# A change to a kernel

A Trainium2 kernel in raw Bass. Each change is traced through the code before it is run; then its result is given, and at the end why.

## The inputs

From the reference program:

~~~python
kernel_name = 'mk_early_fusion_embed_d1_tok_img1024_r4_b71e93'
~~~

The reference program's inputs, by name, type and shape:

~~~text
x: float32 [64, 3, 64, 64]
x_txt: int32 [64, 128]
L0_tok_W: float32 [256, 768]
L0_txt_emb0: float32 [5000, 256]
L0_txt_emb1: float32 [5000, 64]
L0_txt_emb2: float32 [40000, 16]
L0_txt_emb3: float32 [217735, 4]
L0_txt_W0: float32 [256, 256]
L0_txt_W1: float32 [256, 64]
L0_txt_W2: float32 [256, 16]
L0_txt_W3: float32 [256, 4]
L0_attn_W_in: float32 [256, 256]
L0_attn_W_router: float32 [4, 256]
L0_attn_W_kv: float32 [256, 256]
L0_attn_W_beta: float32 [128, 256]
L0_attn_b_beta: float32 [4, 32]
L0_attn_W_q: float32 [32, 256]
L0_attn_W_out: float32 [256, 32]
L0_ffn_gate_w: float32 [8, 256]
L0_ffn_down_w: float32 [8, 64, 256]
L0_ffn_down_b: float32 [8, 64]
L0_ffn_up_w: float32 [8, 256, 64]
L0_ffn_up_b: float32 [8, 256]
~~~

## The kernel

This version passes the check below. Parts that the changes do not touch are left out, as marked.

~~~python
from contextlib import ExitStack
import concourse.bass as bass
from concourse import mybir
P = 128
ALU = mybir.AluOpType
ACT = mybir.ActivationFunctionType
AX = mybir.AxisListType
# ... lines 8 to 18 stand in the diff
    DK = D // P
    NS = w_out.shape[1 - 1] // 4
    NP = w_proj.shape[2]
    TG = GT // B
    NT = GT // P
    NG = T // TG
    TG_TXT = TXT_TILES // NT
    TILES = NG * NT
    NB = P // NS
    KO, VO, BO, QO = 0, P, 2 * P, 3 * P
    OPW = 3 * P + NS
    LO = OPW
    SLOTS = B // NB
    UA = 2 * NB
    XM = 4
    E = up_b.shape[0]
    C = w_down.shape[3]
    ROWS = [e.shape[0] for e in embs]
    WID = [e.shape[1] for e in embs]
    NE = len(embs)
    COL = [sum(WID[:i]) for i in range(NE + 1)]
    XW = COL[NE]
    LOW = [sum(ROWS[:i]) for i in range(NE)]
    XS = 4
# ... lines 43 to 48 stand in the diff
    route_d = nc.dram_tensor("route_dram", [NB, TILES, NB, 2, 2, SLOTS], F32).ap()
    gate_d = nc.dram_tensor("gate_dram", [B, T + 1, P], F32).ap()
    sq_d = nc.dram_tensor("sq_dram", [B, T + 1, P], F32).ap()
    topi = nc.dram_tensor("top_index_dram", [B, 2], U32).ap()
    with ExitStack() as whole:
        def sb(ctx, name, shape, dt=F32):
            return ctx.enter_context(nc.sbuf_tensor(name, shape, dt))
        def sem(name):
            return whole.enter_context(nc.semaphore(name))
        ps = whole.enter_context(nc.psum_tensor("ps", [P, 8, 512], F32))
        EARLY = IG * FK * GT
        held = sb(whole, "held", [P, EARLY + TILES * D])
        early = held[:, 0:EARLY]
        H = held[:, EARLY:EARLY + TILES * D].rearrange("p (k d) -> p k d", d=D)
        sm = sb(whole, "sm", [P, TILES, NB])
# ... lines 64 to 75 stand in the diff
        eps_t = sb(whole, "eps_t", [P, 1])
        wout_sb, wout_in = sb(whole, "wout_sb", [P, D]), sem("wout_in")
        sq = early[:, 0:2 * UNIT].rearrange("p (u j f) -> p u j f", u=2, j=NT)
        gate = sb(whole, "gate", [P, 2, NT, P])
        sq_in = [sem(f"sq_in{u}") for u in range(2)]
        def load_gated(sp, g, u):
            for tp in range(2):
                for dst, src in ((sq, sq_d), (gate, gate_d)):
                    sp.dma_start(dst[B * tp:B * tp + B, u],
# ... lines 85 to 93 stand in the diff
        KT = early[:, KT_AT:EARLY].rearrange("p (g n v t s) -> p g n v t s", v=2, g=5, n=NB, t=TG)
# ... lines 95 to 103 stand in the diff
                             keyT_d[g, :, :, ds(b * TG, TG)].rearrange("n j t s -> j n (t s)")).then_inc(ops_in[v], 16)
                sp.dma_start(KT[NS * g:NS * g + NS, NB, g, v].rearrange("p t s -> p (t s)"),
                             qT_d[g, :, ds(b * TG, TG)].rearrange("j t s -> j (t s)")).then_inc(ops_in[v], 16)
        def load_key_rows(sp, b, v, quadrants):
            for c in quadrants:
                for g in range(NB):
                    p0 = 32 * c + NB * g
                    sp.dma_start(KV[p0:p0 + NB, v, :, :, NS * g:NS * g + NS].rearrange("p t x f -> p (t x) f"),
                                 kvb_d[2 * g + c // 2, ds(b * TG, TG), :, KO:KO + P].rearrange(
                                     "t (x k) (n j) -> k n (t x) j", k=2, n=NB)[c % 2]).then_inc(ops_in[v], 16)
        def load_value_rows(sp, b, v):
            for k in range(2):
# ... lines 116 to 125 stand in the diff
            wtxt_sb = sb(ctx, "wtxt_sb", [P, 3, D])
            win_sb = sb(ctx, "win_sb", [P, DK, D])
            wproj_sb = sb(ctx, "wproj_sb", [P, DK, NP])
            bb_sb = sb(ctx, "bb_sb", [P, P])
            idx_sb = sb(ctx, "idx_sb", [P, TXT_TILES], I32)
            idx_f = sb(ctx, "idx_f", [P, TXT_TILES])
            below = sb(ctx, "below", [P, TXT_TILES])
            rel = sb(ctx, "rel", [P, NE, TXT_TILES], I32)
            rel_g = sb(ctx, "rel_g", [P, XS, NE, NT], I32)
            xcat = sb(ctx, "xcat", [P, XS, NT, XW])
            xcatT = sb(ctx, "xcatT", [P, NT, 3, P])
            stats = sb(ctx, "stats", [P, NT, 6])
            mv = sb(ctx, "mv", [P, NT, 2])
            std = sb(ctx, "std", [P, NT])
            rstd = sb(ctx, "rstd", [P, NT])
# ... lines 141 to 146 stand in the diff
            opb = sb(ctx, "opb", [P, 2, NT, OPW])
            kT = sb(ctx, "kT", [P, 2, NB, TG, SLOTS])
            qT = sb(ctx, "qT", [NS, 2, NB, TG, SLOTS])
            router_lg = sb(ctx, "router_lg", [P, TILES, NB])
            mx = sb(ctx, "mx", [P, TILES])
            ex, rank, cmp = (xcat[:, u].rearrange("p j w -> p (j w)")[:, 0:TILES * 4].rearrange("p (k n) -> p k n", n=4)
                             for u in range(3))
# ... lines 154 to 160 left out
            patch_in = [sem(f"patch_in{g}") for g in range(IG)]
            masks_step, masks_ready = sem("masks_step"), sem("masks_ready")
            idx_step, rel_ready = sem("idx_step"), sem("rel_ready")
            patch_h = sem("patch_h")
            xcat_clear, rel_staged = sem("xcat_clear"), sem("rel_staged")
            gathered = [sem(f"gathered{u}") for u in range(XS)]
            xcatT_ps, xcatT_ready = sem("xcatT_ps"), primed["xcatT_ready"]
            h_ps, h_ready = primed["h_ps"], sem("h_ready")
            stats_ready, mv_ready, std_ready, rstd_ready = (sem("stats_ready"), sem("mv_ready"),
                                                            sem("std_ready"), sem("rstd_ready"))
            xn_ready, xnT_ps, xnT_ready = sem("xn_ready"), primed["xnT_ps"], sem("xnT_ready")
            p1_ps, sg_ready, xpT_ready = primed["p1_ps"], sem("sg_ready"), primed["xpT_ready"]
            p2_ps, p2_read_act, kn_ready = primed["p2_ps"], primed["p2_read_act"], primed["kn_ready"]
            knorm_ready, knorm_step = sem("knorm_ready"), sem("knorm_step")
# ... lines 175 to 180 stand in the diff
            STORES = 16 * 2 * NT
            def store(sp, n, u):
                sp.wait_ge(kn_ready, n + 1 + PRIMED)
                sp.wait_ge(opb_ready, n + 1 + PRIMED)
                for j in range(NT):
                    for tp in range(2):
                        sp.dma_start(kvb_d[:, ds(n * TG + (2 * j + tp), 1)].rearrange("q o s f -> q (o s) f"),
                                     opb[B * tp:B * tp + B, u, j, 0:3 * P]).then_inc(opb_stored[u], 16)
            def store_columns(sp, n, u):
                sp.wait_ge(kqT_read, n + 1 + PRIMED)
                sp.dma_start(keyT_d[:, :, :, ds(n * TG, TG)].rearrange("g n j t s -> (n j) g (t s)"),
# ... lines 192 to 197 stand in the diff
                             kvb_d[:, ds(n * TG, TG), :, BO:BO + P].rearrange("q t s f -> q (t s) f")).then_inc(
                                 compacted, 16)
            with nc.Block() as block:
                @block.sync
                def _(sp):
                    sp.dma_start(idx_sb[:], idx).then_inc(idx_in, 16)
                    sp.dma_start(wtok_sb[:], wtok).then_inc(wtok_in, 16)
                    for g in range(IG):
# ... lines 206 to 209 left out
                    sp.dma_start(wproj_sb[:], w_proj).then_inc(weights_in, 16)
                    sp.dma_start(bb_sb[:], b_beta).then_inc(weights_in, 16)
                    sp.dma_start(consts_sb[:], consts).then_inc(consts_in, 16)
                    store(sp, 0, 0)
                    store_columns(sp, 0, 0)
                    with sp.Fori(0, NG // 2 - 1) as i:
                        for u in range(2):
# ... lines 217 to 222 stand in the diff
                    sp.wait_ge(kt_clear, 1)
                    sp.wait_ge(kqT_stored[0], 16 * NG + PRIMED)
                    load_key_columns(sp, 0, 0)
                @block.gpsimd
                def _(pool):
                    nc.gpsimd.memset(ident[:], 0.0).then_inc(masks_step, 1)
                    nc.gpsimd.memset(fold[:], 0.0).then_inc(masks_step, 1)
# ... lines 230 to 238 left out
                    def gather(n, u):
                        pool.wait_ge(xcat_clear, n + 1)
                        pool.wait_ge(rel_staged, n + 1)
                        pool.sem_inc(turns_pool, 1)
# ... lines 243 to 251 left out
                    pool.wait_ge(patch_h, IG)
                    nc.gpsimd.memset(KT, 0.0).then_inc(kt_clear, 1)
                @block.vector
                def _(dve):
# ... lines 256 to 259 left out
                    for t in range(NE):
# ... lines 261 to 263 left out
                        nc.vector.scalar_tensor_tensor(rel[:, t, :], idx_f[:], float(LOW[t]), below[:],
                                                       ALU.subtract, ALU.add).then_inc(rel_ready, 1)
# ... lines 266 to 268 left out
                    def stage_rows(n, u):
                        nc.vector.tensor_copy(rel_g[:, u], rel[:, :, ds(n * NT, NT)]).then_inc(rel_staged, 1)
                    for u in range(XS):
                        stage_rows(u, u)
                    nc.vector.memset(KV[:, 0], 0.0).then_inc(kv_clear, 1)
                    for u in range(1, XS):
                        clear_slot(u)
                    def norm_stats(n):
                        dve.wait_ge(h_ready, n + 1)
                        dve.wait_ge(xn_ready, n)
                        dve.sem_inc(turns_dve, 1)
                        for j in range(NT):
                            nc.vector.bn_stats(stats[:, j, :], H[:, ds(n * NT + j, 1), :].rearrange(
                                "p o d -> p (o d)")).then_inc(stats_ready, 1)
                        dve.wait_ge(stats_ready, n * NT + NT)
                        dve.sem_inc(turns_dve, 1)
# ... lines 285 to 287 left out
                    def norm_apply(n):
# ... lines 289 to 292 left out
                        for j in range(NT):
                            ins = nc.vector.tensor_scalar(
                                xn[:, j, :], H[:, ds(n * NT + j, 1), :].rearrange("p o d -> p (o d)"),
                                mv[:, j, 0:1], rstd[:, j:j + 1], ALU.subtract, ALU.mult)
                        ins.then_inc(xn_ready, 1)
                    def text_evacuate(n, j):
                        dve.wait_ge(xcatT_ps, n * NT + j + 1)
                        dve.wait_ge(h_ps, n + PRIMED)
                        nc.vector.tensor_copy(xcatT[:, j, 0:2, :], ps[:, 2 + j % 2, 0:2 * P].rearrange(
# ... lines 302 to 307 stand in the diff
                            text_evacuate(n, 1)
                        if not last:
                            norm_stats(n + 1)
# ... lines 311 to 316 stand in the diff
                        if not last:
                            norm_apply(n + 1)
                        if again:
                            stage_rows(n + XS, u)
                            clear_slot(u)
                        dve.wait_ge(ksq_ready, n + 1)
                        nc.vector.tensor_reduce(
# ... lines 324 to 326 left out
                        dve.wait_ge(opb_ready, n + PRIMED)
                        nc.vector.tensor_tensor(
                            beta_in[:], P2_PS[:, :, BO:BO + P], bb_sb[:].unsqueeze(1).to_broadcast([P, NT, P]),
                            ALU.add).then_inc(beta_in_ready, 1)
                        nc.vector.tensor_copy(router_lg[:, ds(n * NT, NT), :], P2_PS[:, :, LO:LO + NB])
                        dve.wait_ge(knorm_ready, n + 1)
                        nc.vector.tensor_scalar(knorm[:], knorm[:], 1e-6, None, ALU.add).then_inc(knorm_step, 1)
                        dve.wait_ge(knorm_step, 2 * n + 1)
                        nc.vector.reciprocal(knorm[:], knorm[:]).then_inc(knorm_step, 1)
                        dve.wait_ge(knorm_step, 2 * n + 2)
                        nc.vector.scalar_tensor_tensor(
# ... lines 338 to 343 stand in the diff
                        for u in range(XS):
# ... lines 345 to 350 stand in the diff
                        act.wait_ge(mv_ready, n + 1)
                        nc.scalar.activation(std[:], mv[:, :, 1], ACT.Sqrt, bias=eps_t[:]).then_inc(std_ready, 1)
                    def turned(n):
                        act.wait_ge(xnT_ps, n + 1 + PRIMED)
                        act.wait_ge(p1_ps, n + PRIMED)
                        nc.scalar.activation(xnT, XNT_PS, ACT.Copy).then_inc(xnT_ready, 1)
                    def group(n, u, text, last):
# ... lines 358 to 366 left out
                        nc.scalar.activation(opb[:, u, :, VO:VO + P], P2_PS[:, :, VO:VO + P], ACT.Copy)
                        nc.scalar.activation(opb[:, u, :, QO:QO + NS], P2_PS[:, :, QO:QO + NS],
# ... lines 369 to 375 left out
                        nc.scalar.activation(opb[:, u, :, BO:BO + P], beta_in[:], ACT.Sigmoid).then_inc(opb_ready, 1)
                        if text:
                            act.wait_ge(h_ps, n + 1 + PRIMED)
                            nc.scalar.activation(H[:, ds((n + IG) * NT, NT), :], H_PS, ACT.Copy).then_inc(h_ready, 1)
# ... lines 380 to 387 left out
                    act.dma_start(qT_d[:, :, 0, :].rearrange("g j s -> (g j) s"),
                                  KV[:, 0, 0, 0, 0:SLOTS]).then_inc(zero_filled, 16)
                    for g in range(IG):
                        act.wait_ge(patch_h, g + 1)
# ... lines 392 to 402 left out
                    for n in range(TG_TXT, NG):
                        group(n, n % 2, False, n == NG - 1)
                @block.tensor
                def _(pe):
                    pe.wait_ge(wtok_in, 16)
                    for g in range(IG):
                        pe.wait_ge(patch_in[g], 16)
                        for j in range(NT):
                            for k in range(FK):
                                mm = nc.tensor.matmul(ps[:, 4 * g + j // 2, (j % 2) * D:(j % 2) * D + D],
                                                      patch_sb[:, g, k, j * P:(j + 1) * P], wtok_sb[:, k, :],
                                                      start=(k == 0), stop=(k == FK - 1))
                        mm.then_inc(patch_h, 1)
# ... lines 416 to 444 left out
                    def group(n, u, text, text_after, last):
# ... lines 446 to 453 left out
                        if text:
                            text_transpose(n, 2, u)
                            text_transpose(n, 3, u)
                            pe.wait_ge(h_ready, n + IG)
# ... lines 458 to 475 left out
                        for j in range(NT):
                            nc.tensor.transpose(ps[:, 4, j * P:(j + 1) * P], opb[:, u % 2, j, KO:KO + P], ident[:])
                            mm = nc.tensor.transpose(ps[0:NS, 5, j * P:(j + 1) * P], opb[:, u % 2, j, QO:QO + NS],
# ... lines 479 to 485 left out
                    for n in range(TG_TXT - XS, NG):
                        group(n, n % XS, n < TG_TXT, n + 1 < TG_TXT, n == NG - 1)
# ... lines 488 to 491 left out
            def store_route(eng, tp):
                for k in range(3):
                    for h in range(2):
                        eng.wait_ge(routeT_ready, 2 * k + h + 1)
                        eng.dma_start(
                            route_d[:, CT * k:CT * k + CT, :, tp, h].rearrange("g k n s -> (k n) g s"),
                            routeT[0:NB * CT, k, h, B * tp:B * tp + B].rearrange("p (g s) -> p g s", g=NB)
                        ).then_inc(route_out, 16)
            with nc.Block() as block:
                @block.sync
                def _(sp):
                    store(sp, NG - 1, 1)
# ... lines 504 to 509 stand in the diff
                    sp.wait_ge(kqT_stored[1], 16 * NG + PRIMED)
                    sp.wait_ge(route_out, 16 * 12)
                @block.gpsimd
                def _(pool):
                    pool.wait_ge(p2_ps, NG + PRIMED)
                    nc.gpsimd.memset(KV[:, 1], 0.0).then_inc(kv_clear, 1)
# ... lines 516 to 521 left out
                def _(dve):
# ... lines 523 to 530 left out
                    nc.vector.tensor_tensor(ex, router_lg[:], per_tile(mx[:]),
                                            ALU.subtract).then_inc(logits_centred, 1)
                    link(nc.vector.memset(rank, 0.0))
                    for m in range(3):
# ... lines 535 to 539 left out
                        link(nc.vector.scalar_tensor_tensor(rank[:, :, m], rank[:, :, m], float(3 - m), tot[:],
                                                            ALU.add, ALU.subtract))
# ... lines 542 to 559 left out
                def _(pe):
                    pe.wait_ge(route_ready, 1)
                    pe.wait_ge(consts_in, 16)
                    for k in range(3):
                        nc.tensor.matmul(
                            ps[0:NB * CT, k, 0:P], rank[:, CT * k:CT * k + CT, :].rearrange("p t n -> p (t n)"),
                            by_place, start=True, stop=True).then_inc(route_ps, 1)
        with scan:
            S = sb(scan, "S", [P, SLOTS * P])
            keep = sb(scan, "keep", [P, SLOTS * P])
            decayed = sb(scan, "decayed", [P, 2, UNIT])
            brep = sb(scan, "brep", [P, 2, 2, 2 * UNIT])
            route = sb(scan, "route", [P, 2, TG // 2, NB, 2, 2, SLOTS])
            delta = sb(scan, "delta", [P, XM, TG, P])
            seen = sb(scan, "seen", [P, NT, P])
# ... lines 575 to 581 stand in the diff
            scaled_ready, keep_ready = sem("scaled_ready"), sem("keep_ready")
            route_in = [sem(f"route_in{v}") for v in range(2)]
            brep_in = [sem(f"brep_in{q}") for q in range(2)]
            BODY = 2 * TG
            BODIES = T // BODY
            def at(a, X):
                u = 2 * X + (1 - a if X == 0 else a)
                return slice(u * UNIT, u * UNIT + UNIT)
            def of_half(X):
                return slice(2 * X * UNIT, 2 * X * UNIT + 2 * UNIT)
# ... lines 592 to 599 left out
            BETA = ps[:, 4, :]
            def new_half(X):
                return ps[:, 5 + X:7 + X, :].rearrange("p k f -> p (k f)")
            def load_brep(eng, k, q):
                for g in range(NB):
                    eng.dma_start(
                        brep[NS * g:NS * g + NS, q],
                        beta_d[2 * g + 1:2 * g + 2, ds(k * 2, 2)].rearrange("o t s f -> o t (s f)").to_broadcast(
                            [NS, 2, 2 * UNIT])).then_inc(brep_in[q], 16)
# ... lines 609 to 614 stand in the diff
                                route[NS * g:NS * g + NS, v].rearrange("p k n t h s -> p (k n t h s)"),
                                route_d[ds(g, 1), ds(b * (TG // 2), TG // 2)].rearrange(
                                    "g k n t h s -> g (k n t h s)").to_broadcast([NS, 2 * TG * NB * SLOTS])).then_inc(
                                        route_in[v], 16)
                    def flush(w, q, steps):
                        for c in range(4):
                            sp.dma_start(
                                sq_d[:, ds(w * 4, steps)].rearrange("(g a x k) t f -> a k g x (t f)", a=2, x=XM, k=2)[
# ... lines 623 to 625 left out
                    def load_seen(b):
# ... lines 627 to 630 left out
                        for tp in range(2):
                            sp.dma_start(seen[B * tp:B * tp + B],
                                         sq_d[:, ds(b * TG, TG), :].rearrange("b (j tp) f -> tp b j f", tp=2)[tp]
                                         ).then_inc(seen_in, 16)
                    def store_gate(b):
                        sp.wait_ge(seen_ready, b + 1)
                        for tp in range(2):
                            sp.dma_start(gate_d[:, ds(b * TG, TG), :].rearrange("b (j tp) f -> tp b j f", tp=2)[tp],
                                         seen[B * tp:B * tp + B]).then_inc(gate_out, 16)
                    def batch(b, v, first, last):
                        for p in range(4):
# ... lines 642 to 646 left out
                                flush(b * 2 + p // 2, p // 2, 4)
                            if p == 0 and not first:
                                load_seen(b - 1)
                            if p == 2 and not first:
                                store_gate(b - 1)
                            if p == 0:
                                sp.wait_ge(state_ready, b * 32 + 4)
# ... lines 654 to 659 stand in the diff
                                                 qT_d[g, :, T, :]).then_inc(ops_in[1 - v], 16)
                            elif p == 1:
                                load_key_rows(sp, b + 1, 1 - v, (3,))
# ... lines 663 to 668 stand in the diff
                        batch(v, v, v == 0, False)
                    with sp.Fori(1, BODIES - 1) as i:
                        for v in range(2):
                            batch(i * 2 + v, v, False, False)
                    batch(T // TG - 2, 0, False, False)
                    batch(T // TG - 1, 1, False, True)
                    load_seen(T // TG - 1)
# ... lines 676 to 684 left out
                def _(pool):
                    def step(t, r, X):
                        pool.wait_ge(state_ready, t * 4 + (2 * X + 2))
                        nc.gpsimd.tensor_tensor(
                            decayed[:, X], S[:, at(1, X)],
                            brep[:, (r // 2) % 2, r % 2, X * UNIT:(X + 1) * UNIT], ALU.mult).then_inc(decayed_ready, 1)
# ... lines 691 to 737 left out
                def _(pe):
# ... lines 739 to 745 left out
                                    ps[32 * c:32 * c + 32, X, m * P:(m + 1) * P],
                                    key_columns(r // TG, r % TG, s), S[:, f0:f0 + P], start=False,
                                    stop=(m == 1))
                        mm.then_inc(r_ps, 1)
                    def seed_value(r, X):
                        nc.tensor.matmul(R[X], spread_v, KV[:, r // TG, r % TG, 2 * X:2 * X + 2, :].rearrange(
                            "p m f -> p (m f)"), start=True, stop=False)
# ... lines 753 to 759 stand in the diff
                            arg_open[a], 1)
                    def outer(t, r, X):
                        pe.wait_ge(delta_ready, t * 2 + (X + 1))
                        pe.wait_ge(decay_a, t * 2 + (X + 1))
                        pe.wait_ge(seed_b, t * 2 + (X + 1))
                        for k in range(2):
                            for m in range(2):
                                for a in range(2):
                                    c = 2 * a + k
                                    u = 2 * m + k
                                    mm = nc.tensor.matmul(
                                        ARG[a][X][:, u * P:(u + 1) * P],
                                        KV[32 * c:32 * c + 16, r // TG, r % TG, 2 * X + m, :],
# ... lines 773 to 778 left out
                    def body(i, last):
                        for r in range(BODY):
# ... lines 781 to 783 left out
                            for X in range(2):
# ... lines 785 to 787 left out
                                if tail and X:
                                    pe.wait_ge(ops_in[0], (T // BODY) * OPS_PER_BATCH + 64)
                                retrieve(ty, ry, Y)
                                if not (tail and X):
                                    open_arg(1, Y)
                                if X == 0 and nxt % TG == 0 and not tail:
                                    v = nxt // TG
                                    pe.wait_ge(ops_in[v], (i + (1 if v == 0 else 0)) * OPS_PER_BATCH + OPS_PER_BATCH)
                                seed_value(nxt, X)
                                if not tail:
                                    spread_beta(i * BODY + (r + 1), nxt, X)
# ... lines 799 to 804 stand in the diff
                    for X in range(2):
                        seed_value(0, X)
                        open_arg(0, X)
                    retrieve(0, 0, 0)
                    open_arg(1, 0)
                    spread_beta(0, 0, 1)
                    for i in range(BODIES):
# ... lines 812 to 814 left out
                def _(dve):
                    def decay(t, X):
# ... lines 817 to 819 left out
                        nc.vector.tensor_tensor(ARG[0][X], BETA, S[:, at(0, X)], ALU.mult).then_inc(decay_a, 1)
                    def residual(t, r, X):
                        dve.wait_ge(r_ps, t * 2 + (X + 1))
                        nc.vector.tensor_tensor(
                            delta[:, 2 * X:2 * X + 2, r % TG, :], R[X].rearrange("p (m f) -> p m f", m=2),
                            mask.unsqueeze(1).to_broadcast([P, 2, P]), ALU.mult).then_inc(delta_ready, 1)
# ... lines 826 to 853 left out
                    nc.vector.memset(zero16[:], 0.0).then_inc(zero16_ready, 1)
                    dve.wait_ge(consts_in, 16)
# ... lines 856 to 862 left out
        after = whole.enter_context(ExitStack())
# ... lines 864 to 872 left out
        with ExitStack() as ctx:
            z = early[:, 4 * UNIT:6 * UNIT].rearrange("p (u j f) -> p u j f", u=2, j=NT)
            zT = early[:, 6 * UNIT:7 * UNIT].rearrange("p (j c) -> p j c", j=NT)
            xn = early[:, 7 * UNIT:11 * UNIT].rearrange("p (u j d) -> p u j d", u=2, j=NT)
# ... lines 877 to 885 left out
            z_step, z_ready = sem("z_step"), primed["z_ready"]
            stats2, mv2, std2, rstd2, xn2 = sem("stats2"), sem("mv2"), sem("std2"), sem("rstd2"), sem("xn2")
            shift_ready, xn2_act = sem("shift_ready"), sem("xn2_act")
            xt_ps, xt_read, pool_ps = primed["xt_ps"], primed["xt_read"], sem("pool_ps")
            def groups(eng, turn):
                for g in range(2):
                    turn(g, g, g == 0, False)
                with eng.Fori(1, NG // 2 - 1) as i:
                    for u in range(2):
                        turn(i * 2 + u, u, False, False)
                for u in range(2):
                    turn(NG - 2 + u, u, False, u == 1)
            with nc.Block() as block:
                @block.sync
                def _(sp):
# ... lines 901 to 907 left out
                    for dst, src in ((wd_sb, w_down), (wu_sb, w_up), (gw_sb, gate_w), (iota_sb, iota8),
                                     (upb_sb, up_b), (downb_sb, down_b)):
                        sp.dma_start(dst[:], src).then_inc(gate_in, 16)
                    sp.wait_ge(last_out, 16)
                    with sp.Fori(2, NG // 2) as i:
# ... lines 913 to 917 left out
                def _(pool):
                    def block_output(g, u):
# ... lines 920 to 926 left out
                        nc.gpsimd.tensor_tensor(
                            z[:, u].rearrange("p j (n i) -> p j n i", n=NB),
                            z[:, u].rearrange("p j (n i) -> p j n i", n=NB),
                            sm[:, ds(g * NT, NT), :].unsqueeze(3).to_broadcast([P, NT, NB, NS]),
# ... lines 931 to 933 left out
                    with pool.Fori(1, NG // 2) as i:
# ... lines 935 to 937 left out
                def _(act):
# ... lines 939 to 943 left out
                    def turned(g):
                        act.wait_ge(xt_ps, g + 1 + PRIMED)
                        for k in range(DK):
                            nc.scalar.activation(XT[:, k, :, ds(g * TG, TG)].rearrange("p b t -> p t b"),
                                                 ps[:, 6 + k, :].rearrange("p (t b) -> p t b", b=B),
                                                 ACT.Copy).then_inc(xt_read, 1)
                    def turn(g, u, first, last):
# ... lines 951 to 959 left out
                        for j in range(BY_ACT):
                            ins = nc.scalar.activation(
                                xn[:, u, j, :], H[:, ds(g * NT + j, 1), :].rearrange("p o d -> p (o d)"),
# ... lines 963 to 970 left out
                    turned(NG - 1)
                @block.vector
                def _(dve):
                    def turn(g, u, first, last):
                        hg = H[:, ds(g * NT, NT), :].rearrange("p (q k) d -> p q k d", k=2)
# ... lines 976 to 979 left out
                        dve.sem_inc(turns_dve, 1)
                        for j in range(NT):
                            ins = nc.vector.bn_stats(stats[:, j, :], H[:, ds(g * NT + j, 1), :].rearrange(
# ... lines 983 to 985 left out
                        dve.sem_inc(turns_dve, 1)
# ... lines 987 to 996 left out
                        for j in range(BY_ACT, NT):
                            ins = nc.vector.tensor_scalar(
                                xn[:, u, j, :], H[:, ds(g * NT + j, 1), :].rearrange("p o d -> p (o d)"),
                                mv[:, j, 0:1], rstd[:, j:j + 1], ALU.subtract, ALU.mult)
# ... lines 1001 to 1003 left out
                def _(pe):
# ... lines 1005 to 1046 left out
                    transposes(NG - 1, (NG - 1) % 2)
                    time_sum((NG - 1) % 2, False, True)
        with ExitStack() as ctx:
# ... lines 1050 to 1184 left out
            def experts(engine, b, n, k):
                _, values = nc.values_load_multi_w_load_instructions(
                    idx_row[:].rearrange("o (b k) -> o b k", k=2)[:, ds(b, n), k], engines=[engine],
                    min_val=0, max_val=E - 1)
                return values
            def down_operands(s, k, e):
                return wd_st[:, s, :, k, :], wd_sb[:, ds(e, 1), :, :].rearrange("p o k c -> p (o k) c")
            def column(a, b):
                return a[:, ds(b, 1)]
            def freed(b, row):
                return None if row is not None and row + LEAD < SL else b + (LEAD + 1 - SL)
            def up_operands(b, s, k, e):
                rows = slice(C * k, C * k + C)
                return (wu_st[rows, s, :], wu_sb[rows, ds(e, 1), :].rearrange("p o d -> p (o d)"),
                        twcol[rows, ds(b, 1)])
# ... lines 1200 to 1212 left out
            with nc.Block() as block:
                @block.gpsimd
                def _(pool):
                    def choose(b, n):
                        return list(experts(mybir.EngineType.Pool, b, n, 1))
                    def stage(b, s, e, before):
                        if before is not None:
                            pool.wait_ge(up_ps, before)
# ... lines 1221 to 1229 left out
                def _(dve):
                    def choose(b, n):
                        return list(experts(mybir.EngineType.DVE, b, n, 0))
                    def stage(b, s, e, before):
                        if before is not None:
                            dve.wait_ge(up_ps, before)
# ... lines 1236 to 1238 left out
                    def evacuate(b, s):
                        dve.wait_ge(up_ps, b + 1)
                        nc.vector.tensor_scalar(
                            XT[:, 1, ds(b, 1), :].rearrange("p o t -> p (o t)"), ps[:, 4 + 2 * (s % 2) + 1, 0:T],
# ... lines 1243 to 1253 left out
                def _(act):
# ... lines 1255 to 1258 left out
                    def evacuate(b, s):
                        act.wait_ge(up_ps, b + 1)
                        nc.scalar.activation(
                            XT[:, 0, ds(b, 1), :].rearrange("p o t -> p (o t)"), ps[:, 4 + 2 * (s % 2), 0:T],
# ... lines 1263 to 1280 left out
                def _(pe):
                    def down(b, s):
                        pe.wait_ge(wd_dve, b + 1)
                        pe.wait_ge(wd_act, b + 1)
                        for k in range(DK):
                            mm = nc.tensor.matmul(ps[:, s % 4, 0:T], wd_st[:, s, k].rearrange("p e c -> p (e c)"),
                                                  XT[:, k, ds(b, 1), :].rearrange("p o t -> p (o t)"),
# ... lines 1288 to 1305 left out
        staged, out_ps, sum_ready, stored = sem("staged"), sem("out_ps"), primed["sum_ready"], sem("stored")
        with nc.Block() as block:
            def stage_src(g, k):
                return XT[:, k, :, ds(g * TG, TG)].rearrange("p b t -> p t b")
# ... lines 1310 to 1312 left out
            def _(act):
# ... lines 1314 to 1320 left out
                with act.Fori(1, NG // 2) as i:
# ... lines 1322 to 1324 left out
            def _(pe):
# ... lines 1326 to 1337 left out
                with pe.Fori(1, NG // 2) as i:
# ... lines 1339 to 1341 left out
            def _(dve):
                with dve.Fori(0, NG // 2) as i:
                    for u in range(2):
                        g = i * 2 + u
                        hg = H[:, ds(g * NT, NT), :]
# ... lines 1347 to 1351 left out
            def _(sp):
                with sp.Fori(0, NG) as g:
                    sp.wait_ge(sum_ready, g + 1 + PRIMED)
                    for tp in range(2):
                        sp.dma_start(
                            out[:, ds(g * TG, TG), :].rearrange("b (j tp) d -> tp b j d", tp=2)[tp],
                            H[B * tp:B * tp + B, ds(g * NT, NT), :]).then_inc(stored, 16)
                sp.wait_ge(stored, 16 * 2 * NG)
def kernel(x, x_txt, L0_tok_W, L0_txt_emb0, L0_txt_emb1, L0_txt_emb2, L0_txt_emb3, L0_txt_W0, L0_txt_W1,
           L0_txt_W2, L0_txt_W3, L0_attn_W_in, L0_attn_W_router, L0_attn_W_kv, L0_attn_W_beta, L0_attn_b_beta,
           L0_attn_W_q, L0_attn_W_out, L0_ffn_gate_w, L0_ffn_down_w, L0_ffn_down_b, L0_ffn_up_w, L0_ffn_up_b):
    import numpy as np
    import concourse.bacc as bacc
    from concourse.bass_utils import run_bass_kernel_spmd
    A = np.asarray
    x, x_txt = A(x), A(x_txt)
    B, CI, IM, _ = x.shape
# ... lines 1369 to 1371 left out
    T = G * G + x_txt.shape[1]
    NB, NS = L0_attn_b_beta.shape
    E, C, _ = L0_ffn_down_w.shape
    def side_by_side(a, b):
        t = np.zeros((a.shape[0] + b.shape[0], a.shape[1] + b.shape[1]), np.float32)
        t[:a.shape[0], :a.shape[1]] = a
        t[a.shape[0]:, a.shape[1]:] = b
        return t
    def chunks(w):
        return w.reshape(-1, 128, w.shape[1]).transpose(1, 0, 2)
    feat = x.reshape(B, CI, G, PA, G, PA).transpose(1, 3, 5, 2, 4, 0).reshape(CI * PA * PA, G * G * B)
    feat = feat.reshape(-1, 128, (G * G) // 8, 8 * B).transpose(2, 1, 0, 3)
    kv = A(L0_attn_W_kv).reshape(NB, 2, NS, -1)
# ... lines 1385 to 1401 stand in the diff
        "wtok": chunks(A(L0_tok_W).T),
        "idx": x_txt.T.reshape(-1, 128).T,
        "emb0": side_by_side(A(L0_txt_emb0), A(L0_txt_emb1)), "emb1": side_by_side(A(L0_txt_emb2), A(L0_txt_emb3)),
        "wtxt": np.concatenate([A(w).T for w in (L0_txt_W0, L0_txt_W1, L0_txt_W2, L0_txt_W3)], 0),
        "w_in": chunks(A(L0_attn_W_in).T),
        "w_proj": chunks(proj),
        "b_beta": np.broadcast_to(A(L0_attn_b_beta).reshape(1, NB * NS), (128, NB * NS)),
        "w_out": np.concatenate([A(L0_attn_W_out).T] * 4, 0),
        "gate_w": chunks(A(L0_ffn_gate_w).T),
        "w_down": A(L0_ffn_down_w).transpose(2, 0, 1).reshape(D // 128, 128, E, C).transpose(1, 2, 0, 3),
        "w_up": np.concatenate([up, up], 0),
# ... lines 1413 to 1418 stand in the diff
    feed, aps = {}, {}
    for name, a in arrays.items():
        a = np.ascontiguousarray(a)
        feed[f"{name}_dram"] = a
        aps[name] = nc.dram_tensor(f"{name}_dram", a.shape, mybir.dt.from_np(a.dtype), kind="ExternalInput").ap()
    out = nc.dram_tensor("out_dram", (B, T, D), F32, kind="ExternalOutput").ap()
# ... lines 1425 to 1428 left out
~~~

## The check

Each version is built for the chip and then run in the instruction-level simulator with its race detector on. The run must end, and the outputs must be finite and agree with the reference within bounds. A version can fail by a data race, a semaphore race, a deadlock, NaN or inf, wrong values, a read of memory that it has not written, or a refusal by the build. The simulator fills memory that was never written with NaN and refuses most reads of bytes that still belong to an earlier tile.

## Change 1, to the kernel above

~~~diff
--- before.py
+++ after.py
@@ -8,11 +8,13 @@
 F32 = mybir.dt.float32
 I32 = mybir.dt.int32
 U32 = mybir.dt.uint32
+BF16 = mybir.dt.bfloat16
 ds = bass.ds
 EPS_LN = 1e-5
 PRIMED = 1
+PARTS_AHEAD = 128
 def early_fusion_kernel(nc, patches, wtok, idx, embs, wtxt, w_in, w_proj, b_beta, w_out,
-                        gate_w, w_down, w_up, up_b, down_b, iota8, consts, out):
+                        gate_w, w_down, w_up, up_b, down_b, iota8, consts, pick, out):
     IG, _, FK, GT = patches.shape
     TXT_TILES = idx.shape[1]
     B, T, D = out.shape
@@ -43,6 +45,7 @@
     XK = [(0, P), (P, P), (2 * P, XW - 2 * P)]
     UNIT = 4 * P
     kvb_d = nc.dram_tensor("kvb_dram", [UA, T, SLOTS // 2, 3 * P], F32).ap()
+    parts_d = nc.dram_tensor("parts_dram", [T, 3, B, P], BF16).ap()
     beta_d = nc.dram_tensor("beta_dram", [UA, T, SLOTS // 2, P], F32).ap()
     keyT_d = nc.dram_tensor("keyT_dram", [NB, NB, NS, T, SLOTS], F32).ap()
     qT_d = nc.dram_tensor("qT_dram", [NB, NS, T + 1, SLOTS], F32).ap()
@@ -64,12 +67,14 @@
         primed = {name: sem(name) for name in (
             "h_ps", "xnT_ps", "xcatT_ready", "p2_ps", "opb_ready", "p1_ps", "xpT_ready", "kss_ready",
             "p2_read_act", "kn_ready", "kqT_read", "tanh_ready", "xt_ps", "xt_read", "sum_ready", "z_ready",
-            "opb_stored0", "opb_stored1", "kqT_stored0", "kqT_stored1", "sq_out0", "sq_out1")}
+            "opb_stored0", "opb_stored1", "parts_stored0", "parts_stored1", "kqT_stored0", "kqT_stored1", "sq_out0", "sq_out1")}
         with nc.Block() as block:
             @block.sync
             def _(sp):
                 for s in primed.values():
                     sp.sem_inc(s, PRIMED)
+                for u in range(2):
+                    sp.sem_inc(primed[f"parts_stored{u}"], PARTS_AHEAD)
         turns_dve, turns_pool = sem("turns_dve"), sem("turns_pool")
         ident = sb(whole, "ident", [P, P])
         fold = sb(whole, "fold", [P, B])
@@ -85,9 +90,8 @@
                                  src[:, ds(g * TG + 1, TG), :].rearrange("b (j tp) f -> tp b j f", tp=2)[tp]
                                  ).then_inc(sq_in[u], 16)
         scan = whole.enter_context(ExitStack())
-        consts_sb, consts_in = sb(scan, "consts_sb", [P, 5, P]), sem("consts_in")
-        spread_v, spread_b, mask = consts_sb[:, 0, :], [consts_sb[:, 1 + X, :] for X in range(2)], consts_sb[:, 3, :]
-        by_place = consts_sb[:, 4, :]
+        consts_sb, consts_in = sb(scan, "consts_sb", [P, 3, P]), sem("consts_in")
+        spread_v, mask, by_place = (consts_sb[:, k, :] for k in range(3))
         KV = sb(scan, "KV", [P, 2, TG, XM, P])
         KT_COL = 2 * TG * SLOTS
         KT_AT = EARLY - 5 * NB * KT_COL
@@ -95,9 +99,11 @@
         def key_columns(v, t, s):
             at = KT_AT + (v * TG + t) * SLOTS + s
             return held[:, at:at + 31 * KT_COL + 1:KT_COL]
+        parts_stored = [primed[f"parts_stored{u}"] for u in range(2)]
         kv_clear, kt_clear, zero_filled = sem("kv_clear"), sem("kt_clear"), sem("zero_filled")
         ops_in = [sem(f"ops_in{v}") for v in range(2)]
-        OPS_PER_BATCH = 16 * 28
+        OPS_PER_BATCH = 16 * 27
+        PART_ROWS = TG * 3 * NB
         def load_key_columns(sp, b, v):
             for g in range(NB):
                 sp.dma_start(KT[NS * g:NS * g + NS, g, :, v].rearrange("p n t s -> p n (t s)"),
@@ -116,10 +122,6 @@
                 sp.dma_start(KV[16 + UA * k:16 + UA * k + UA, v].rearrange("p t x f -> p (t x) f"),
                              kvb_d[:, ds(b * TG, TG), :, VO:VO + P].rearrange("q t (x k) f -> k q (t x) f", k=2)[k]
                              ).then_inc(ops_in[v], 16)
-            for X in range(2):
-                sp.dma_start(KV[32 * X + 48:32 * X + 52, v].rearrange("p t x f -> p t (x f)"),
-                             beta_d[:, ds(b * TG, TG), 4 * X:4 * X + 4].rearrange(
-                                 "(g a) t s f -> a g t (s f)", a=2)[0]).then_inc(ops_in[v], 16)
         with ExitStack() as ctx:
             patch_sb = early.rearrange("p (g k t) -> p g k t", g=IG, k=FK)
             wtok_sb = sb(ctx, "wtok_sb", [P, FK, D])
@@ -141,6 +143,8 @@
             xn = KV[:, 1, 0:2].rearrange("p t x f -> p (t x f)").rearrange("p (j d) -> p j d", j=NT)
             xnT, sg, xpT = (KV[:, 1, 2 * k:2 * k + 2].rearrange("p k x f -> p k (x f)") for k in (1, 2, 3))
             beta_in = sb(ctx, "beta_in", [P, NT, P])
+            parts = wtok_sb[:].rearrange("p k d -> p (k d)").bitcast(BF16).rearrange(
+                "p (u j q f) -> p u j q f", u=2, j=NT, q=3)
             ksq = sb(ctx, "ksq", [P, NT, P])
             kss = sb(ctx, "kss", [P, NT, NB])
             knorm = sb(ctx, "knorm", [P, NT, NB])
@@ -175,6 +179,8 @@
             kqT_ps, kqT_read = sem("kqT_ps"), primed["kqT_read"]
             kqT_stored = [primed[f"kqT_stored{u}"] for u in range(2)]
             compacted = sem("compacted")
+            parts_step, parts_ready = sem("parts_step"), sem("parts_ready")
+            PARTS_STORES = 16 * 2 * NT
             ksq_ready, kss_ready, beta_in_ready = sem("ksq_ready"), primed["kss_ready"], sem("beta_in_ready")
             opb_ready = primed["opb_ready"]
             opb_stored = [primed[f"opb_stored{u}"] for u in range(2)]
@@ -192,6 +198,12 @@
                              kT[:, u].rearrange("p g t s -> p g (t s)")).then_inc(kqT_stored[u], 16)
                 sp.dma_start(qT_d[:, :, ds(n * TG + 1, TG)].rearrange("g j t s -> j g (t s)"),
                              qT[:, u].rearrange("p g t s -> p g (t s)")).then_inc(kqT_stored[u], 16)
+            def store_parts(sp, n, u):
+                sp.wait_ge(parts_ready, n + 2)
+                for j in range(NT):
+                    for tp in range(2):
+                        sp.dma_start(parts_d[ds(n * TG + (2 * j + tp), 1)].rearrange("o q b f -> b (o q) f"),
+                                     parts[B * tp:B * tp + B, u, j]).then_inc(parts_stored[u], 16)
             def compact(sp, n, u):
                 sp.wait_ge(opb_stored[u], (n - u) * (STORES // 2) + STORES + PRIMED)
                 sp.dma_start(beta_d[:, ds(n * TG, TG)].rearrange("q t s f -> q (t s) f"),
@@ -217,6 +229,8 @@
                             store(sp, i * 2 + (u + 1), 1 - u)
                             store_columns(sp, i * 2 + (u + 1), 1 - u)
                             compact(sp, i * 2 + u, u)
+                            store_parts(sp, i * 2 + u, u)
+                    store_parts(sp, NG - 2, 0)
                     sp.wait_ge(zero_filled, 16)
                     load_key_rows(sp, 0, 0, range(4))
                     load_value_rows(sp, 0, 0)
@@ -302,6 +316,18 @@
                             "p (k c) -> p k c", k=2))
                         nc.vector.tensor_copy(xcatT[0:XK[2][1], j, 2, :],
                                               ps[0:XK[2][1], 2 + j % 2, 2 * P:3 * P]).then_inc(xcatT_ready, 1)
+                    def split_beta(n, u, value):
+                        dve.wait_ge(opb_ready, n + 1 + PRIMED)
+                        dve.wait_ge(parts_stored[u], value)
+                        beta = opb[:, u, :, BO:BO + P]
+                        nc.vector.tensor_copy(parts[:, u, :, 0], beta).then_inc(parts_step, 1)
+                        dve.wait_ge(parts_step, n * 3 + 4)
+                        nc.vector.tensor_tensor(beta_in[:], beta, parts[:, u, :, 0], ALU.subtract).then_inc(parts_step, 1)
+                        dve.wait_ge(parts_step, n * 3 + 5)
+                        nc.vector.tensor_copy(parts[:, u, :, 1], beta_in[:]).then_inc(parts_step, 1)
+                        dve.wait_ge(parts_step, n * 3 + 6)
+                        nc.vector.tensor_tensor(parts[:, u, :, 2], beta_in[:], parts[:, u, :, 1],
+                                                ALU.subtract).then_inc(parts_ready, 1)
                     def group(n, u, text, again, last):
                         if text:
                             text_evacuate(n, 0)
@@ -311,6 +337,9 @@
                         if text:
                             text_evacuate(n, 2)
                             text_evacuate(n, 3)
+                        before = 1 - u % 2
+                        split_beta(n - 1, before,
+                                   n * (PARTS_STORES // 2) + (PARTS_AHEAD + PRIMED - (1 + before) * (PARTS_STORES // 2)))
                         dve.wait_ge(sg_ready, n + 1)
                         dve.wait_ge(p2_ps, n + PRIMED)
                         nc.vector.tensor_tensor(xpT, P1_PS, sg, ALU.mult).then_inc(xpT_ready, 1)
@@ -338,6 +367,9 @@
                             opb[:, u % 2, :, KO:KO + P].rearrange("p j (n i) -> p j n i", n=NB),
                             P2_PS[:, :, KO:KO + P].rearrange("p j (n i) -> p j n i", n=NB), -1.0,
                             knorm[:].unsqueeze(3).to_broadcast([P, NT, NB, NS]), ALU.mult, ALU.mult).then_inc(kn_ready, 1)
+                    dve.wait_ge(patch_h, IG)
+                    nc.vector.memset(opb[:, 1, :, BO:BO + P], 0.0).then_inc(parts_step, 1)
+                    dve.wait_ge(parts_step, 1)
                     norm_stats(0)
                     norm_apply(0)
                     with dve.Fori(0, TG_TXT // XS - 1) as i:
@@ -345,6 +377,7 @@
                             group(i * XS + u, u, True, True, False)
                     for n in range(TG_TXT - XS, NG):
                         group(n, n % XS, n < TG_TXT, False, n == NG - 1)
+                    split_beta(NG - 1, 1, (NG - 2) * (PARTS_STORES // 2) + PARTS_AHEAD + PRIMED)
                 @block.scalar
                 def _(act):
                     def norm_std(n):
@@ -504,6 +537,7 @@
                     store_columns(sp, NG - 1, 1)
                     compact(sp, NG - 2, 0)
                     compact(sp, NG - 1, 1)
+                    store_parts(sp, NG - 1, 1)
                     sp.dma_start(wout_sb[:], w_out).then_inc(wout_in, 16)
                     sp.wait_ge(compacted, 16 * NG)
                     store_route(sp, 0)
@@ -575,7 +609,10 @@
             seen_in, seen_step, seen_ready, gate_out = sem("seen_in"), sem("seen_step"), sem("seen_ready"), sem("gate_out")
             state_ready, r_ps, delta_ready, flushed = (sem("state_ready"), sem("r_ps"), sem("delta_ready"),
                                                        [primed[f"sq_out{q}"] for q in range(2)])
-            zero16, zero16_ready = sb(scan, "zero16", [P, UNIT], mybir.dt.bfloat16), sem("zero16_ready")
+            KB = sb(scan, "KB", [P, 2, SLOTS // 2 * P], BF16)
+            pick_sb, pick_in = sb(scan, "pick_sb", [P, TG * P // 2], I32), sem("pick_in")
+            pick_step = pick_sb[:].bitcast(BF16).rearrange("p (t f) -> p t f", t=TG)
+            zero16, zero16_ready = sb(scan, "zero16", [P, UNIT], BF16), sem("zero16_ready")
             arg_open = [sem(f"arg_open{a}") for a in range(2)]
             beta_ps, decay_a, seed_b, decayed_ready = sem("beta_ps"), sem("decay_a"), sem("seed_b"), sem("decayed_ready")
             round_ps, arg_ps, tanh_ready = sem("round_ps"), sem("arg_ps"), primed["tanh_ready"]
@@ -609,6 +646,11 @@
             with nc.Block() as block:
                 @block.sync
                 def _(sp):
+                    def load_beta_parts(b, v):
+                        sp.dma_start(
+                            KB[0:PART_ROWS, v],
+                            parts_d[ds(b * TG, TG)].rearrange("t q b f -> (t q) (b f)").rearrange(
+                                "r (g w) -> (r g) w", g=NB)[:, 0:SLOTS // 2 * P]).then_inc(ops_in[v], 16)
                     def load_route(b, v):
                         for g in range(NB):
                             sp.dma_start(
@@ -654,6 +696,7 @@
                                 if not last:
                                     load_key_rows(sp, b + 1, 1 - v, (0, 1, 2))
                                     load_value_rows(sp, b + 1, 1 - v)
+                                    load_beta_parts(b + 1, 1 - v)
                             if p == 1 and last:
                                 for g in range(NB):
                                     sp.dma_start(KT[NS * g:NS * g + NS, NB, g, 1 - v, 0, :],
@@ -663,6 +706,10 @@
                                 load_key_columns(sp, b + 1, 1 - v)
                             if p == 2 and not last:
                                 load_route(b + 1, 1 - v)
+                    sp.dma_start(pick_sb[:], pick).then_inc(pick_in, 16)
+                    for u in range(2):
+                        sp.wait_ge(parts_stored[u], PARTS_STORES * (NG // 2) + PARTS_AHEAD + PRIMED)
+                    load_beta_parts(0, 0)
                     load_route(0, 0)
                     sp.wait_ge(kv_clear, 2)
                     for v in range(2):
@@ -753,7 +800,7 @@
                     def spread_beta(t, r, X):
                         if not (isinstance(t, int) and t == 0 and X == 0):
                             pe.wait_ge(decay_a, t * 2 + X)
-                        nc.tensor.matmul(BETA, spread_b[X], KV[:, r // TG, r % TG].rearrange("p x f -> p (x f)"),
+                        nc.tensor.matmul(BETA, pick_step[0:PART_ROWS, r % TG], KB[0:PART_ROWS, r // TG, X * UNIT:X * UNIT + UNIT],
                                          start=True, stop=True).then_inc(beta_ps, 1)
                     def open_arg(a, X):
                         nc.tensor.matmul(ARG[a][X], zero16[:, 0:P], zero16[:], start=True, stop=False).then_inc(
@@ -799,6 +846,7 @@
                                     pe.wait_ge(tanh_ready, t * 4 + (2 * X + 2 + PRIMED))
                                     open_arg(0, X)
                     pe.wait_ge(consts_in, 16)
+                    pe.wait_ge(pick_in, 16)
                     pe.wait_ge(zero16_ready, 1)
                     pe.wait_ge(ops_in[0], OPS_PER_BATCH)
                     spread_beta(0, 0, 0)
@@ -1385,17 +1433,19 @@
     wb = A(L0_attn_W_beta).reshape(NB, NS, -1)
     proj = np.concatenate([kv[:, 0].reshape(NB * NS, -1), kv[:, 1].reshape(NB * NS, -1), wb.reshape(NB * NS, -1),
                            A(L0_attn_W_q), A(L0_attn_W_router)], 0).T
-    consts = np.zeros((128, 5, 128), np.float32)
+    consts = np.zeros((128, 3, 128), np.float32)
+    pick = np.zeros((128, 8, 128), np.uint16)
     for g in range(4):
         for k in range(4):
             consts[16 + 8 * (k % 2) + 2 * g + k // 2, 0, 32 * k + 4 * g:32 * k + 4 * g + 4] = 1.0
-            consts[32 * k + 4 * g:32 * k + 4 * g + 4, 3] = -np.kron(np.eye(4), np.ones(32))
-            consts[32 * k + 16 + g, 3] = 1.0
-        for X in range(2):
-            consts[32 * X + 48 + g, 1 + X, 32 * g:32 * g + 32] = 1.0
+            consts[32 * k + 4 * g:32 * k + 4 * g + 4, 1] = -np.kron(np.eye(4), np.ones(32))
+            consts[32 * k + 16 + g, 1] = 1.0
+        for t in range(8):
+            for q in range(3):
+                pick[12 * t + 4 * q + g, t, 32 * g:32 * g + 32] = 0x3F80
     for b in range(128):
         a, X = b // 8 % 2, b // 4 % 2
-        consts[b, 4, b // 16 * 16 + 8 * X + 4 * (a if X else 1 - a) + b % 4] = 1.0
+        consts[b, 2, b // 16 * 16 + 8 * X + 4 * (a if X else 1 - a) + b % 4] = 1.0
     up = A(L0_ffn_up_w).transpose(2, 0, 1)
     arrays = {
         "patches": feat,
@@ -1413,6 +1463,7 @@
         "up_b": A(L0_ffn_up_b),
         "down_b": A(L0_ffn_down_b),
         "consts": consts,
+        "pick": pick.reshape(128, -1).view(np.int32),
         "iota8": np.tile(np.arange(E, dtype=np.float32), (B, 1)),
     }
     nc = bacc.Bacc("TRN2", target_bir_lowering=False, num_devices=1)
~~~

### Trace

1. The diff, hunk by hunk.
   - Head: `BF16`, `PARTS_AHEAD = 128`, new argument `pick`.
   - DRAM: `parts_d` [T,3,B,P] in bf16.
   - Priming: `parts_stored0/1` get 1 plus 128.
   - Constants: five planes become three; `spread_b` goes.
   - `OPS_PER_BATCH` goes from 16·28 to 16·27; `PART_ROWS = TG*3*NB`; the beta rows of KV are no longer loaded.
   - `parts` is a bf16 view over `wtok_sb`; new semaphores `parts_step` and `parts_ready`.
   - SP: `store_parts`. DVE: `split_beta`, a memset of `opb[:, 1, :, BO:BO + P]`, and calls in each group and at the end.
   - Scan: `KB`, `pick_sb`, `load_beta_parts`; `spread_beta` uses bf16 operands into PSUM bank 4.
   - Host: `consts` and `pick` are rebuilt.

2. Sizes. `8 * B` in the host reshape and `B * tp` give B=64, GT=512, TG=8, NT=4. NB=4, NS=32, SLOTS=16, UNIT=512 and D=256. The `parts` view needs 2·4·3·128 = 3072 bf16 elements, so FK=6 with `[P, FK, D]`; then EARLY=6144 and `KT_AT` = 6144−5·4·256 = 1024, which agrees with `sq`. T is taken as 144 and NG as 18, which fits the three route chunks.

3. Does the new matmul give the same beta? The old one put beta of batch 16g+4X+s on partitions 32g..32g+31. The new load views `parts_d` as rows (t q) of 8192, then splits g=4 at 2048 per row and keeps 0:1024, so row 12t+4q+g holds batches 16g..16g+7. `pick[12 * t + 4 * q + g, t, 32 * g:32 * g + 32] = 0x3F80` is bf16 1.0 on those rows. The slice `X * UNIT:X * UNIT + UNIT` takes batches 4X..4X+3. K=96, M=128, N=512 in one bank, both operands bf16. The three parts sum in fp32 PSUM. The index map agrees.

4. `ops_in`: key columns 8, key rows 16, value rows 2, beta parts 1, together 27. Batch 0 gets 26 in the first block and 1 from `load_beta_parts(0, 0)`. The tail wait of 9·432+64 still fits. KB slot 1−v is overwritten after `sp.wait_ge(state_ready, b * 32 + 4)`, later than the last `spread_beta` of batch b−1. `pick_in` is awaited on PE before its first use.

5. `parts_stored`. Start 129; each group adds 8·16 = 128. In group n even the value is 64n+1: n=0 gives 1, n=2 gives 129, n=4 gives 257, which is group 1 stored. For n odd it is 64n+65: n=1 gives 129, n=3 gives 257, group 0 stored. The last call waits 16·64+129 = 1153, eight groups on slot 1. All agree, and SP's final 128·9+129 agrees too.

6. `parts_ready`. Group 0 runs `split_beta(-1, 1, 1)`, giving 1; group 1 splits group 0, giving 2. `store_parts(n)` waits n+2, correct. Slot 1 of the dummy call is never stored. Its input is the zeroed `opb` slot. The view over `wtok_sb` is written only after `dve.wait_ge(patch_h, IG)`, when PE has read the weights. The loop order on SP does not close a cycle: `split_beta(n)` needs only `opb_ready` and earlier stores.

7. `parts_step`: do the waits cover the producers? The memset carries `.then_inc(parts_step, 1)` and `dve.wait_ge(parts_step, 1)`, so the count is 1 before the first group. In `split_beta(-1)`:
   - the copy into `parts[:, 1, :, 0]` takes the count to 2 when it completes;
   - the wait after it is `n * 3 + 4` = 1, already met by the memset;
   - the subtract reads `parts[:, u, :, 0]`, and nothing has waited for the copy;
   - the subtract takes the count to 3; the next wait is `n * 3 + 5` = 2, met by the first copy alone;
   - the second copy reads `beta_in`, which the subtract writes, unawaited;
   - the second copy takes it to 4; the wait is `n * 3 + 6` = 3, met by the subtract;
   - the last subtract reads `parts[:, u, :, 1]`, which the second copy writes, unawaited.

8. Does a later trip recover? Entering `split_beta(0)` the count is 4; the copy makes it 5 and the wait is 4. For group 8 the entry count is 1+9·3 = 28, the copy makes 29, and the wait is 28. For group 17 the entry is 1+18·3 = 55, the copy makes 56 and the wait is 55. Each wait is one increment short throughout: the waits count three per call, and the memset's extra one is not in them.

9. Does queue order on VectorE close it? The Trainium skill's page on VectorE perf modes says that the drain between instructions does not make a same-engine read-after-write safe, and that the tail of a tile just written is read stale without a semaphore. The neighbouring code treats it so: `dve.wait_ge(knorm_step, 2 * n + 1)` stands between `tensor_scalar` and `reciprocal`. Nothing else stands between the copy and the subtract, so the access pair is unordered on every schedule.

10. Other places. `beta_in` is taken over after `opb_ready` shows that the sigmoid read it. `opb` slot reuse is held by `beta_in_ready` of the later group, which follows the split on DVE.

11. Space in the scan, in bytes per partition. held 98304, KV 32768, S and keep 16384, decayed 4096, brep 16384, route 8192, delta 16384, seen 2048 and gate 4096 make 198656. consts 1536, sm 1152, wout 1024, ident 512, fold 256, eps_t 32, KB 4096, pick 2048 and zero16 1024 make 11680. The total is 210336, below about 212992, so the printed allocations fit.

12. Weighing. Shapes, values, DMA counts and store handshakes agree. The one fault is in `split_beta`: three read-after-write pairs on VectorE whose waits are each met by the previous increment. It comes first in group 0 and in every group after it, so the race detector should report a data race on `parts` there. Stale bits would be a small numeric matter beside it.

Verdict before the run: it fails with a data race (chance of passing: 4 in 100).

### Result

The version failed with a data race.

~~~text
RaceCondition: Single-core race (core 0)
READ(wtok_sb) without proper synchronization with prior op WRITE(wtok_sb) which is DVE instruction #45, but this READ is only synchronized with DVE instructions through #36.
Prior Instruction I-721 : DVE TensorCopy wait:S[parts_stored1]>=R[DVE_tmp_718] out=[dt.bfloat16@wtok_sb_set+1536:[[3072, 128], [384, 4], [1, 128]]] in=[dt.float32@opb_set+1920:[[3328, 128], [416, 4], [1, 128]]]  update:S[parts_step]++1
Current Instruction I-729 : DVE TensorTensor wait:S[parts_step]>=R[DVE_tmp_726] out=[dt.float32@beta_in_set:[[512, 128], [1, 512]]] in=[dt.float32@opb_set+1920:[[3328, 128], [416, 4], [1, 128]], dt.bfloat16@wtok_sb_set+1536:[[3072, 128], [384, 4], [1, 128]]] op=AluOpType.subtract  update:S[parts_step]++1
Prior Instruction Traceback:
  File
~~~

## Trying a fix

Step 7 found it. I-721 (DVE #45) is the copy into slot 1 (offset 1536) and I-729 the subtract reading it; synchronization reaches only #36. All three `parts_step` waits need one more. Separately, the `parts_stored` waits for the last `parts` stores stand only after `wtok_sb` is released.

~~~diff
--- before.py
+++ after.py
@@ -322,9 +322,9 @@
                         beta = opb[:, u, :, BO:BO + P]
                         nc.vector.tensor_copy(parts[:, u, :, 0], beta).then_inc(parts_step, 1)
-                        dve.wait_ge(parts_step, n * 3 + 4)
+                        dve.wait_ge(parts_step, n * 3 + 5)
                         nc.vector.tensor_tensor(beta_in[:], beta, parts[:, u, :, 0], ALU.subtract).then_inc(parts_step, 1)
-                        dve.wait_ge(parts_step, n * 3 + 5)
+                        dve.wait_ge(parts_step, n * 3 + 6)
                         nc.vector.tensor_copy(parts[:, u, :, 1], beta_in[:]).then_inc(parts_step, 1)
-                        dve.wait_ge(parts_step, n * 3 + 6)
+                        dve.wait_ge(parts_step, n * 3 + 7)
                         nc.vector.tensor_tensor(parts[:, u, :, 2], beta_in[:], parts[:, u, :, 1],
                                                 ALU.subtract).then_inc(parts_ready, 1)
@@ -543,4 +543,6 @@
                     store_route(sp, 0)
                     sp.wait_ge(kqT_stored[1], 16 * NG + PRIMED)
+                    for u in range(2):
+                        sp.wait_ge(parts_stored[u], PARTS_STORES * (NG // 2) + PARTS_AHEAD + PRIMED)
                     sp.wait_ge(route_out, 16 * 12)
                 @block.gpsimd
@@ -708,6 +710,4 @@
                                 load_route(b + 1, 1 - v)
                     sp.dma_start(pick_sb[:], pick).then_inc(pick_in, 16)
-                    for u in range(2):
-                        sp.wait_ge(parts_stored[u], PARTS_STORES * (NG // 2) + PARTS_AHEAD + PRIMED)
                     load_beta_parts(0, 0)
                     load_route(0, 0)
~~~

For n = -1 the waits become 2, 3 and 4, exactly the counts after copy, subtract and second copy; every call adds three, so later groups agree and none waits for an increment still to come. Moving the `parts_stored` waits before the block's end puts them ahead of the release of `wtok_sb`; 1281 remains reachable. Remaining risk lies in the new scan loads and the left-out lines, which the first race hid. Chance of passing: 84 in 100.

The patched version passed the check.

The pass confirms the raised waits, which cure the race; no run was on a chip. Moving the `parts_stored` waits from the scan to the end of the second block makes them come earlier. No run tested it alone. `wtok_sb` is released there, but that a scan tensor is written over those bytes before the old wait rests partly on left-out lines.

## Why change 1 failed

The rule that decides it rests on the code's own counting and on the Trainium skill's VectorE page: a VectorE instruction that reads what the one just before it wrote needs an explicit drain between them or a wait that cannot be met before that write's increment. Before the change these lines did not exist, and beta went out in fp32 with the `opb` rows.

A chip is exposed too: the skill page reports stale reads measured between consecutive Vector operations without a semaphore.

The trace in hindsight. Step 7 decided it, and step 8's counts recount correctly.

Step 12 is false in "Stale bits would be a small numeric matter". With a stale first part, the three parts sum to beta plus the difference between the new and the stale first part, up to the size of beta or of whatever bytes lay there.

Step 2's "T is taken as 144" is an assumption. Step 10's closing of `opb` reuse leans on a scalar-engine wait in left-out lines. Step 11 counts the scan's space but not when `wtok_sb` is given back: as the change stood, the `parts_stored` waits for the last stores from `parts` stood only in the scan.

The patched version's pass settles the doubts on the `parts_stored` counts, `ops_in`, the index map and space for the simulator. It does not show whether the place of the `parts_stored` waits mattered.

To carry over. When a semaphore that orders producers and readers also takes other increments, such as one from a set-up instruction, count from the first call and check that no wait's value can be reached before its own producer's increment.
